# A change to a kernel

A Trainium2 kernel in Tile for eight cores. Each change is traced through the code before it is run; then its result is given, and at the end why.

## The inputs

From the reference program:

~~~python
kernel_name = 'mk_adj_ffn_d1_adj_r2_4bbfc5'
~~~

The reference program's inputs, by name, type and shape, before any split over the cores:

~~~text
x: bfloat16 [10000, 128]
adj: bfloat16 [10000, 10000]
L0_gnn_item_feat: bfloat16 [10000, 128]
L0_gnn_W_item: bfloat16 [128, 128]
L0_gnn_b_item: bfloat16 [128]
L0_gnn_W_user: bfloat16 [128, 128]
L0_gnn_b_user: bfloat16 [128]
L0_ffn_gate_w: bfloat16 [128, 8]
L0_ffn_gate_b: bfloat16 [8]
L0_ffn_w1: bfloat16 [8, 128, 512]
L0_ffn_b1: bfloat16 [8, 512]
L0_ffn_w2: bfloat16 [8, 512, 128]
L0_ffn_b2: bfloat16 [8, 128]
~~~

## The kernel

This version passes the check below. Parts that the changes do not touch are left out, as marked.

~~~python
import numpy as np
from contextlib import ExitStack
import concourse.bass as bass
import concourse.tile as tile
from concourse import mybir, masks
BF = mybir.dt.bfloat16
F32 = mybir.dt.float32
U32 = mybir.dt.uint32
I32 = mybir.dt.int32
ALU = mybir.AluOpType
ACTF = mybir.ActivationFunctionType
AX = mybir.AxisListType
N = 10000
D = 128
E = 8
F = 512
NB = 39
QW = NB * 64
TW = N - 4 * QW
CAP = 1563
S = 10
SIZES = [128] * 8 + [113] * 2
PB = [(0, 13), (13, 13), (26, 13)]
CHUNKS = [[8], [9]]
SPARSE = [[0, 1, 2, 3], [4, 5, 6, 7]]
NBK = 11
def input_shard_spec():
    return {}
def kernel(tc, ins, outs):
    nc = tc.nc
# ... lines 31 to 40 left out
    with es:
# ... lines 42 to 48 left out
        psz = ent(tc.psum_pool(name="psz", bufs=2))
        pse = ent(tc.psum_pool(name="pse", bufs=2))
        psh = ent(tc.psum_pool(name="psh", bufs=2))
        psy_p = ent(tc.psum_pool(name="psy", bufs=2))
        def rowbase(pid, s):
            if s < 8:
                return pid * 256 + (s // 2) * 2048
            return pid * 226 + 8192
        MS = tc.manual_schedule()
        MS.__enter__()
        item_sb = const.tile([128, NB, 2, 130], BF, name="item_sb")
        RAW = {}
        def load_item(j):
            b0, nb = PB[j]
            st = rawp.tile([128, 13 * 256], BF, name="ist", tag="raw")
            stv = st[:].rearrange("p (b f) -> p b f", f=256)
            for a in range(4):
                src = item[a * QW + 64 * b0 : a * QW + 64 * (b0 + nb), :].rearrange("(b r t) d -> r b (t d)", r=32, t=2)
                nc.sync.dma_start(out=stv[32 * a : 32 * a + 32, :, :], in_=src)
            IST[j] = stv
        IST = {}
        def copy_item(j):
            b0, nb = PB[j]
            nc.vector.tensor_copy(item_sb[:, b0 : b0 + nb, :, 0:128], IST[j].rearrange("p b (t d) -> p b t d", t=2))
        def load_adj(s, j):
            b0, nb = PB[j]
            R = SIZES[s]
            raw = rawp.tile([128, 4, 832], BF, name="raw", tag="raw")
            base = rowbase(pid_s, s)
            if R < 128:
                nc.gpsimd.memset(raw[:, 3, :].bitcast(F32), 0.0)
            for a in range(4):
                c0 = a * QW + 64 * b0
                if R == 128:
                    nc.sync.dma_start(
                        out=raw[32 * a : 32 * a + 32, :, :],
                        in_=adj[bass.ds(base, 256), c0 : c0 + 64 * nb].rearrange("(g c k) f -> k c g f", g=4, k=2)[s % 2],
                    )
                else:
                    nc.sync.dma_start(
                        out=raw[32 * a : 32 * a + 32, 0:3, :],
                        in_=adj[bass.ds(base, 192), c0 : c0 + 64 * nb].rearrange("(g c k) f -> k c g f", g=3, k=2)[s % 2],
                    )
                    nc.sync.dma_start(
                        out=raw[32 * a : 32 * a + 17, 3, :],
                        in_=adj[bass.ds(base + 192, 34), c0 : c0 + 64 * nb].rearrange("(c k) f -> k c f", k=2)[s % 2],
                    )
            RAW[s, j] = raw
        TT = {}
        def transp(s, j, half):
            b0, nb = PB[j]
            if half == 0:
                TT[s, j] = tp.tile([128, nb, 128, 2], BF, name="T")
            T = TT[s, j]
            g0 = 2 * half
            Tf = T[:].rearrange("p b c t -> p (b c t)").bitcast(F32).rearrange("p (b g c) -> p g b c", g=4, c=32)
            nc.vector.transpose(
                Tf[:, g0 : g0 + 2], RAW[s, j][:, g0 : g0 + 2, :].bitcast(F32).rearrange("p g (b r) -> p g b r", r=32)
            )
        wu_raw = const.tile([128, 128], BF, name="wu_raw")
        nc.gpsimd.dma_start(out=wu_raw[:], in_=ins["L0_gnn_W_user"][:, :])
        xs = const.tile([128, S, D], BF, name="xs")
# ... lines 111 to 115 left out
        wi_raw = const.tile([128, 128], BF, name="wi_raw")
        nc.gpsimd.dma_start(out=wi_raw[:], in_=ins["L0_gnn_W_item"][:, :])
        bub = const.tile([128, 2, 128], BF, name="bub")
        nc.gpsimd.dma_start(out=bub[:, 0, :], in_=ins["L0_gnn_b_user"][None, :].to_broadcast([128, 128]))
        nc.gpsimd.dma_start(out=bub[:, 1, :], in_=ins["L0_gnn_b_item"][None, :].to_broadcast([128, 128]))
        nc.gpsimd.dma_start(
            out=xs[:113, 8:10, :], in_=x[bass.ds(pid_g * 226 + 8192, 226), :].rearrange("(p k) d -> p k d", k=2)
        )
        idf = const.tile([128, 128], F32, name="idf")
        masks.make_identity(nc, idf[:])
        idb = const.tile([128, 128], BF, name="idb")
        nc.vector.tensor_copy(idb[:], idf[:])
        nc.gpsimd.memset(item_sb[:, :, :, 128:129], 1.0)
        mhalf = const.tile([128, 1], F32, name="mhalf")
        nc.gpsimd.memset(mhalf[:], -0.5)
        item_tail = const.tile([TW, 130], BF, name="item_tail")
        nc.gpsimd.memset(item_tail[:, 128:129], 1.0)
        nc.gpsimd.dma_start(out=item_tail[:, 0:128], in_=item[4 * QW : N, :])
        atail = const.tile([128, S, TW], BF, name="atail")
# ... lines 135 to 142 left out
        zrow = const.tile([1, 512], BF, name="zrow")
        nc.gpsimd.memset(zrow[:], 0.0)
        iota8 = const.tile([128, 8], F32, name="iota8")
        nc.gpsimd.iota(iota8[:], pattern=[[1, 8]], base=0, channel_multiplier=0, allow_small_or_imprecise_dtypes=True)
        gw_r = const.tile([128, 8], BF, name="gw_r")
        gb_r = const.tile([128, 8], BF, name="gb_r")
        b1r = const.tile([8, 512], BF, name="b1r")
        b2r = const.tile([8, 128], BF, name="b2r")
        mask_lt = const.tile([8, 128], F32, name="mask_lt")
        ones_bb = const.tile([128, 128], BF, name="ones_bb")
        thr = const.tile([128, 4], F32, name="thr")
        iotab = const.tile([128, NBK], F32, name="iotab")
        lt8 = const.tile([128, 8, 8], F32, name="lt8")
        b2w = const.tile([1, 8, 128], BF, name="b2w")
        xl = const.tile([128, NBK, 128], BF, name="xl")
        zx = xl[:].rearrange("p b d -> p (b d)")
        Xs = nc.dram_tensor("xs_rows", [128 * NBK, 128], BF)
        Ys = nc.dram_tensor("ys_rows", [128 * NBK, 128], F32)
        gwf = const.tile([128, 8], F32, name="gwf")
        gbf = const.tile([128, 8], F32, name="gbf")
        triu = const.tile([128, 128], BF, name="triu")
        triu_s = const.tile([128, 128], BF, name="triu_s")
        ones_b = const.tile([128, 1], BF, name="ones_b")
        ones_b1 = const.tile([1, 128], BF, name="ones_b1")
        ones_f = const.tile([8, 128], F32, name="ones_f")
        def late_consts():
            nc.gpsimd.dma_start(out=gw_r[:], in_=ins["L0_ffn_gate_w"][:, :])
            nc.gpsimd.dma_start(out=gb_r[:], in_=ins["L0_ffn_gate_b"][None, :].to_broadcast([128, 8]))
            nc.gpsimd.dma_start(out=b1r[:], in_=ins["L0_ffn_b1"][:, :])
            nc.gpsimd.dma_start(out=b2r[:], in_=ins["L0_ffn_b2"][:, :])
            nc.gpsimd.dma_start(out=mask_lt[:], in_=lt_d[bass.ds(pid_g * 8, 8), :])
            nc.gpsimd.memset(triu[:], 1.0)
            nc.gpsimd.affine_select(triu[:], triu[:], pattern=[[1, 128]], compare_op=ALU.is_ge, fill=0.0, base=0, channel_multiplier=-1)
            nc.gpsimd.tensor_tensor(out=triu_s[:], in0=triu[:], in1=idb[:], op=ALU.subtract)
            nc.gpsimd.memset(ones_b[:], 1.0)
            nc.gpsimd.memset(ones_b1[:], 1.0)
            nc.gpsimd.memset(ones_f[:], 1.0)
            nc.gpsimd.memset(ones_bb[:], 1.0)
            nc.gpsimd.iota(thr[:], pattern=[[128, 4]], base=0, channel_multiplier=0, allow_small_or_imprecise_dtypes=True)
            nc.gpsimd.iota(iotab[:], pattern=[[1, NBK]], base=0, channel_multiplier=0, allow_small_or_imprecise_dtypes=True)
            nc.gpsimd.memset(lt8[:], 1.0)
            nc.gpsimd.affine_select(lt8[:], lt8[:], pattern=[[1, 8], [-1, 8]], compare_op=ALU.is_gt, fill=0.0, base=0, channel_multiplier=0)
            nc.gpsimd.dma_start(out=b2w[:], in_=ins["L0_ffn_b2"][None, :, :])
            nc.gpsimd.memset(zx.bitcast(F32), 0.0)
            nc.gpsimd.dma_start(out=Xs[:, :].rearrange("(p b) d -> p (b d)", p=128), in_=zx)
            nc.gpsimd.tensor_copy(gwf[:], gw_r[:])
            nc.gpsimd.tensor_copy(gbf[:], gb_r[:])
        wiT = const.tile([128, 128], F32, name="wiT")
        wuT = const.tile([128, 128], F32, name="wuT")
        bif = const.tile([128, 128], F32, name="bif")
        userB = const.tile([128, S, D], F32, name="userB")
        yv = const.tile([128, S, D], F32, name="yv")
        atT = const.tile([TW, S, 128], BF, name="atT")
        def wprep(raw_w, dst):
            pt = pse.tile([128, 128], BF, name="pt", tag="pse")
            nc.tensor.transpose(pt[:], raw_w[:], idb[:])
            nc.scalar.copy(dst[:], pt[:])
        xnp = const.tile([128, 8, D], BF, name="xnp")
        rs0 = const.tile([128, S], F32, name="rs0")
        mv0 = const.tile([128, S, 2], F32, name="mv0")
        def user_ln(a, b):
            for s in range(a, b):
                st = work.tile([128, 6], F32, name="st")
                nc.vector.bn_stats(st[:], xs[:, s, :])
                nc.vector.bn_aggr(mv0[:, s, :], st[:])
            n = b - a
            nc.gpsimd.tensor_scalar_add(rs0[:, a:b], mv0[:, a:b, 1], 1e-5)
            nc.gpsimd.tensor_tensor(out=rs0[:, a:b], in0=rs0[:, a:b], in1=mhalf[:].to_broadcast([128, n]), op=ALU.pow)
        def user_xn(a, b):
            for s in range(a, b):
                nc.vector.tensor_scalar(yv[:, s, :], xs[:, s, :], mv0[:, s, 0:1], rs0[:, s : s + 1], op0=ALU.subtract, op1=ALU.mult)
        def user_t(a, b):
            n = b - a
            pt = psh.tile([128, 512], F32, name="ptx", tag="psh")
            for s in range(a, b):
                nc.tensor.transpose(pt[:, 128 * (s - a) : 128 * (s - a) + 128], yv[:, s, :], idf[:])
            xuT = hp.tile([128, 512], F32, name="xuT", tag="h")
            nc.scalar.copy(xuT[:, : 128 * n], pt[:, : 128 * n])
            return xuT
        def user_mm(a, b, xuT):
            n = b - a
            pu = psh.tile([128, 512], F32, name="pu", tag="psh")
            for s in range(a, b):
                k = 128 * (s - a)
                nc.tensor.matmul(pu[:, k : k + 128], lhsT=xuT[:, k : k + 128], rhs=wuT[:], start=True, stop=True)
            nc.vector.tensor_tensor(
                out=userB[:, a:b, :],
                in0=pu[:, : 128 * n].rearrange("p (s d) -> p s d", d=128),
                in1=bub[:, 0:1, :].to_broadcast([128, n, 128]),
                op=ALU.add,
            )
        def tails(a, b):
            ptb = pse.tile([TW, 5, 128], BF, name="ptb", tag="pse")
            for s in range(a, b):
                nc.tensor.transpose(ptb[:, s - a, : SIZES[s]], atail[: SIZES[s], s, :], idb[: SIZES[s], : SIZES[s]])
            if b == S:
                nc.scalar.copy(atT[:, a:8, :], ptb[:, : 8 - a, :])
                nc.scalar.copy(atT[:, 8:S, :113], ptb[:, 8 - a : S - a, :113])
            else:
                nc.scalar.copy(atT[:, a:b, :], ptb[:])
        x1 = const.tile([128, S, D], F32, name="x1")
        prb = const.tile([128, S], F32, name="prb")
        oh = const.tile([128, S, 8], BF, name="oh")
        ohf = const.tile([128, S, 8], F32, name="ohf")
        nc.gpsimd.memset(oh[:, 8:10, :], 0.0)
        nc.gpsimd.memset(ohf[:, 8:10, :], 0.0)
        nc.gpsimd.memset(prb[:, 8:10], 1.0)
        nc.gpsimd.memset(x1[:, 8:10, :], 0.0)
        w1 = const.tile([128, E, F], BF, name="w1")
        w2 = const.tile([128, E, 4, D], BF, name="w2")
        b1T = const.tile([128, 8, 4], F32, name="b1T")
        corr_h = const.tile([8, 128], BF, name="corr_h")
        corr_l = const.tile([8, 128], BF, name="corr_l")
        def load_w():
            for h in range(2):
                nc.sync.dma_start(out=w1[:, 4 * h : 4 * h + 4, :], in_=ins["L0_ffn_w1"][4 * h : 4 * h + 4].rearrange("e d f -> d e f"))
            for h in range(2):
                nc.sync.dma_start(
                    out=w2[:, 4 * h : 4 * h + 4], in_=ins["L0_ffn_w2"][4 * h : 4 * h + 4].rearrange("e (p c) d -> p e (c d)", c=4)
                )
        def prep_ffn():
            pt = pse.tile([128, 4, 8], BF, name="ptb1", tag="pse")
            for c in range(4):
                nc.tensor.transpose(pt[:, c, :], b1r[:].rearrange("e (p c) -> e c p", c=4)[:, c, :], idb[:8, :8])
            nc.vector.tensor_copy(b1T[:].rearrange("p e c -> p c e"), pt[:])
            b2f = const.tile([8, 128], F32, name="b2f")
            nc.vector.tensor_copy(b2f[:], b2r[:])
            h0 = const.tile([128, 32], BF, name="h0")
            nc.scalar.activation(h0[:], b1T[:].rearrange("p e c -> p (e c)"), ACTF.Relu)
            hc = const.tile([128, 8, 4, 8], BF, name="hc")
            for e in range(8):
                nc.gpsimd.tensor_scalar_mul(hc[:, e], h0[:, 4 * e : 4 * e + 4][:, :, None].to_broadcast([128, 4, 8]), -1.0)
                nc.gpsimd.memset(hc[:, e, :, e : e + 1], 0.0)
            pc = pse.tile([8, 128], F32, name="pc", tag="pse")
            for ec in range(32):
                nc.tensor.matmul(pc[:], lhsT=hc[:, ec // 4, ec % 4, :], rhs=w2[:, ec // 4, ec % 4, :], start=(ec == 0), stop=(ec == 31))
            corr = const.tile([8, 128], F32, name="corr")
            nc.vector.tensor_tensor(out=corr[:], in0=pc[:], in1=b2f[:], op=ALU.add)
            nc.vector.tensor_copy(corr_h[:], corr[:])
            nc.vector.tensor_tensor(out=corr_l[:], in0=corr[:], in1=corr_h[:], op=ALU.subtract)
        XM = {}
        OT = {}
        CI = {s: (i, c.index(s)) for i, c in enumerate(CHUNKS) for s in c}
        Z = {}
        def main(s):
            R = SIZES[s]
            z = psz.tile([128, 512], F32, name="z")
            Z[s] = z
            k = 0
            for j, (b0, nb) in enumerate(PB):
                T = TT.pop((s, j))
                for b in range(nb):
                    for t in range(2):
                        nc.tensor.matmul(
                            z[:R, 0:129], lhsT=T[:, b, :R, t], rhs=item_sb[:, b0 + b, t, 0:129], start=(j == 0 and b == 0 and t == 0), stop=False
                        )
                    k += 1
                    if k % 3 == 0 and k < 39:
                        yield
            nc.tensor.matmul(z[:R, 0:129], lhsT=atT[:, s, :R], rhs=item_tail[:, 0:129], start=False, stop=True)
        def fin_gen(ph, q0, nq):
            while guard_q:
                yield
            yield from finish(ph, q0, nq)
        def queue_ffn(s):
            ci, gi = CI[s]
            if s == CHUNKS[ci][-1]:
                ffn_q.append(ffn(ci))
            if s == 9:
                ffn_q.append(fin_gen("c", 4, 1))
                cnt_q.append(counts("c", 4, 1))
        held = [0]
        cnt_q = []
        def epilogue(s):
            R = SIZES[s]
            z = Z.pop(s)
            zs = work.tile([128, 129], F32, name="zs")
            nc.scalar.copy(zs[:R, :], z[:R, 0:129])
            yield
            pz = pse.tile([128, 256], F32, name="pz", tag="pse")
            held[0] += 1
            nc.tensor.transpose(pz[:, 0:R], zs[:R, 0:128], idf[:R, :R])
            tmp = work.tile([128, 128], F32, name="tmp")
            nc.scalar.activation(tmp[:R], bif[:R], ACTF.Identity, bias=0.0, scale=zs[:R, 128:129])
            yield
            zT = work.tile([128, 128], F32, name="zT")
            nc.scalar.copy(zT[:, :R], pz[:, 0:R])
            held[0] -= 1
            nc.gpsimd.tensor_tensor(out=tmp[:R], in0=tmp[:R], in1=userB[:R, s, :], op=ALU.add)
            yield
            pre = pse.tile([128, 256], F32, name="pre", tag="pse")
            held[0] += 1
            nc.tensor.matmul(pre[:R, 0:128], lhsT=zT[:, :R], rhs=wiT[:], start=True, stop=True)
            yield
            v = work.tile([128, 128], F32, name="v")
            nc.vector.tensor_tensor(out=v[:R], in0=pre[:R, 0:128], in1=tmp[:R], op=ALU.add)
            held[0] -= 1
            nc.vector.scalar_tensor_tensor(out=x1[:R, s, :], in0=v[:R], scalar=0.0, in1=xs[:R, s, :], op0=ALU.max, op1=ALU.add)
            st = work.tile([128, 6], F32, name="st1")
            nc.vector.bn_stats(st[:R], x1[:R, s, :])
            mv = work.tile([128, 2], F32, name="mv")
            nc.vector.bn_aggr(mv[:R], st[:R])
            yield
            yield
            rs = work.tile([128, 1], F32, name="rs")
            nc.gpsimd.tensor_scalar_add(rs[:R], mv[:R, 1:2], 1e-5)
            nc.gpsimd.tensor_tensor(out=rs[:R], in0=rs[:R], in1=mhalf[:R, 0:1], op=ALU.pow)
            yield
            yield
            xn = work.tile([128, D], F32, name="xn")
            nc.vector.tensor_scalar(xn[:R], x1[:R, s, :], mv[:R, 0:1], rs[:R, 0:1], op0=ALU.subtract, op1=ALU.mult)
            yield
            px = pse.tile([128, 256], F32, name="px", tag="pse")
            held[0] += 1
            nc.tensor.transpose(px[:, 0:R], xn[:R, :], idf[:R, :R])
            xnb = xnp[:, s, :] if s < 8 else work.tile([128, D], BF, name="xnb")
            nc.gpsimd.tensor_copy(xnb[:R], xn[:R])
            yield
            xnT = work.tile([128, 128], F32, name="xnT")
            nc.scalar.copy(xnT[:, :R], px[:, 0:R])
            held[0] -= 1
            yield
            pl = pse.tile([128, 256], F32, name="pl", tag="pse")
            held[0] += 1
            nc.tensor.matmul(pl[:R, 0:8], lhsT=xnT[:, :R], rhs=gwf[:], start=True, stop=True)
            yield
            lg = work.tile([128, 8], F32, name="lg")
            nc.vector.tensor_tensor(out=lg[:R], in0=pl[:R, 0:8], in1=gbf[:R], op=ALU.add)
            held[0] -= 1
            mx = work.tile([128, 8], F32, name="mx")
            nc.vector.max(out=mx[:R], in_=lg[:R])
            ix = work.tile([128, 8], U32, name="ix")
            nc.vector.max_index(out=ix[:R], in_max=mx[:R], in_values=lg[:R])
            ixf = work.tile([128, 1], F32, name="ixf")
            nc.vector.tensor_copy(ixf[:R], ix[:R, 0:1])
            nc.vector.tensor_scalar(oh[:R, s, :], iota8[:R], ixf[:R, 0:1], None, op0=ALU.is_equal)
            nm = work.tile([128, 1], F32, name="nm")
            nc.vector.tensor_scalar_mul(nm[:R], mx[:R, 0:1], -1.0)
            yield
            yield
            if s < 8:
                nc.scalar.activation(work.tile([128, 8], F32, name="ex")[:R], lg[:R], ACTF.Exp, bias=nm[:R, 0:1], scale=1.0, accum_out=prb[:R, s : s + 1])
                nc.gpsimd.tensor_copy(ohf[:R, s, :], oh[:R, s, :])
                for ci, gs in enumerate(SPARSE):
                    if gs[-1] == s:
                        sp_q.append(sparse(ci))
                        cnt_q.append(counts("ab"[ci], 2 * ci, 2))
                return
            Dm = work.tile([128, 8, 128], BF, name="Dm")
            for h in range(2):
                eng = nc.vector if (s == S - 1 and h == 1) else nc.gpsimd
                eng.tensor_tensor(
                    out=Dm[:R, 4 * h : 4 * h + 4, :R],
# ... lines 396 to 398 left out
                )
                yield
            yield
            ci, gi = CI[s]
            if gi == 0:
                XM[ci] = xmp.tile([128, 8, 128], BF, name="XM")
                OT[ci] = xmp.tile([8, 128], BF, name="OT")
            for hf in range(2):
                pm = psh.tile([128, 512], F32, name="pm", tag="psh")
                pmv = pm[:].rearrange("p (e t) -> p e t", e=4)
                nc.tensor.matmul(pmv[:, :, :R], lhsT=xnb[:R, :], rhs=Dm[:R, 4 * hf : 4 * hf + 4, :R], start=True, stop=True)
                nc.scalar.copy(XM[ci][:, 4 * hf : 4 * hf + 4, 128 * gi : 128 * gi + R], pmv[:, :, :R])
                yield
            po = pse.tile([8, 128], BF, name="po", tag="pse")
            held[0] += 1
            nc.tensor.transpose(po[:, :R], oh[:R, s, :], idb[:R, :R])
            yield
            nc.vector.tensor_copy(OT[ci][:, 128 * gi : 128 * gi + R], po[:, :R])
            held[0] -= 1
            queue_ffn(s)
            ex = work.tile([128, 8], F32, name="ex")
            nc.scalar.activation(ex[:R], lg[:R], ACTF.Exp, bias=nm[:R, 0:1], scale=1.0, accum_out=prb[:R, s : s + 1])
            yield
            nc.gpsimd.tensor_copy(ohf[:R, s, :], oh[:R, s, :])
        PY = {}
        ffn_q = []
        guard_q = []
        sp_q = []
        def sparse(ci):
            gs = SPARSE[ci]
            n, s0 = len(gs), gs[0]
            ohc = oh[:, s0 : s0 + n, :]
            while held[0] > 1:
                yield
            ps = pse.tile([128, 256], F32, name="ps", tag="pse")
# ... lines 434 to 436 left out
            nc.tensor.matmul(ppv, lhsT=triu[:], rhs=ohc, start=False, stop=False)
            for j in range(n):
                if j < n - 1:
                    nc.tensor.matmul(ppv[:, j + 1 :, :], lhsT=ones_bb[:], rhs=ohc[:, j : j + 1, :].to_broadcast([128, n - 1 - j, 8]), start=False, stop=False)
                nc.tensor.matmul(pct, lhsT=ones_bb[:], rhs=ohc[:, j, :], start=False, stop=(j == n - 1))
            pc = work.tile([128, 8 * n + 8], F32, name="pc_s")
            nc.vector.tensor_copy(pc[:], ps[:, 0 : 8 * n + 8])
            yield
            pr = pc[:, 0 : 8 * n].rearrange("p (s e) -> p s e", e=8)
            ct = pc[:, 8 * n : 8 * n + 8]
            V = nc.vector
            gt = work.tile([128, 8, n], F32, name="gt")
            V.tensor_tensor(out=gt[:], in0=ct[:, :, None].to_broadcast([128, 8, n]), in1=thr[:, None, :n].to_broadcast([128, 8, n]), op=ALU.is_gt)
            nb = work.tile([128, 8], F32, name="nb")
            V.tensor_reduce(out=nb[:], in_=gt[:], axis=AX.X, op=ALU.add)
            lm = work.tile([128, 8, 8], F32, name="lm")
            V.tensor_tensor(out=lm[:], in0=lt8[:], in1=nb[:, None, :].to_broadcast([128, 8, 8]), op=ALU.mult)
            bs = work.tile([128, 8], F32, name="bs")
            V.tensor_reduce(out=bs[:], in_=lm[:], axis=AX.X, op=ALU.add)
            yield
            w = work.tile([128, n, 8], F32, name="w_s")
            V.scalar_tensor_tensor(out=w[:], in0=pr, scalar=float(NBK), in1=bs[:, None, :].to_broadcast([128, n, 8]), op0=ALU.mult, op1=ALU.add)
            V.tensor_tensor(out=w[:], in0=w[:], in1=ohc, op=ALU.mult)
            m1 = work.tile([128, n], F32, name="m1")
            V.tensor_reduce(out=m1[:], in_=w[:], axis=AX.X, op=ALU.add)
            w2_ = work.tile([128, n, 8], F32, name="w_r")
            V.tensor_tensor(out=w2_[:], in0=pr, in1=ohc, op=ALU.mult)
            rk = work.tile([128, n], F32, name="rk")
            V.tensor_reduce(out=rk[:], in_=w2_[:], axis=AX.X, op=ALU.add)
            yield
            g2 = work.tile([128, n, n - 1], F32, name="g2")
            V.tensor_tensor(out=g2[:], in0=rk[:, :, None].to_broadcast([128, n, n - 1]), in1=thr[:, None, 1:n].to_broadcast([128, n, n - 1]), op=ALU.is_gt)
            kk = work.tile([128, n], F32, name="kk")
            V.tensor_reduce(out=kk[:], in_=g2[:], axis=AX.X, op=ALU.add)
            V.scalar_tensor_tensor(out=m1[:], in0=kk[:], scalar=-float(128 * NBK - 1), in1=m1[:], op0=ALU.mult, op1=ALU.add)
            ix = const.tile([128, n], I32, name=f"ix_s{ci}")
            V.tensor_scalar(ix[:], m1[:], -float(NBK), None, op0=ALU.add)
            en = work.tile([128, 8], F32, name="en")
            V.tensor_tensor(out=en[:], in0=bs[:], in1=nb[:], op=ALU.add)
            cm = work.tile([128, NBK, 8], F32, name="cm")
            V.tensor_tensor(out=cm[:], in0=iotab[:, :, None].to_broadcast([128, NBK, 8]), in1=en[:, None, :].to_broadcast([128, NBK, 8]), op=ALU.is_ge)
            ebf = work.tile([128, NBK], F32, name="ebf")
            V.tensor_reduce(out=ebf[:], in_=cm[:], axis=AX.X, op=ALU.add)
            eb = const.tile([128, NBK], I32, name=f"eb_s{ci}")
            V.tensor_scalar(eb[:], ebf[:], 7.0, None, op0=ALU.min)
            yield
            dm = []
            for j, s in enumerate(gs):
                d = nc.gpsimd.indirect_dma_start(
                    out=Xs[:, :], out_offset=bass.IndirectOffsetOnAxis(ap=ix[:, j : j + 1], axis=0), in_=xnp[:, s, :], in_offset=None
                )
                for o in dm:
                    tc.declare_no_dep(d.ins, o.ins, reason="rows of different tokens")
                dm.append(d)
            for _ in range(9):
                yield
            nc.sync.dma_start(out=xl[:].rearrange("p b d -> p (b d)"), in_=Xs[:, :].rearrange("(p b) d -> p (b d)", p=128))
            for _ in range(5):
                yield
            XT = const.tile([128, NBK, 128], BF, name="XT")
            for b0 in range(0, NBK, 8):
                k = min(8, NBK - b0)
                pt = psh.tile([128, 8, 128], BF, name="pt_s", tag="psh")
                for b in range(k):
                    nc.tensor.transpose(pt[:, b, :], xl[:, b0 + b, :], idb[:])
                nc.scalar.copy(XT[:, b0 : b0 + k, :], pt[:, :k, :])
                yield
            Yb = const.tile([128, NBK, 128], F32, name="Yb")
            pend = []
            pyb = [None]
            def second(b, h, v):
                if b % 4 == 0:
                    pyb[0] = psy_p.tile([128, 512], F32, name="py")
                    nc.tensor.matmul(pyb[0][:, :], lhsT=zrow[:, 0:128], rhs=zrow[:, :], start=True, stop=False)
                o = pyb[0][:, 128 * (b % 4) : 128 * (b % 4) + 128]
                for f in range(4):
                    nc.tensor.matmul(o, lhsT=h[:, f, :], rhs=w2[:, bass.ds(v, 1), f, :], start=False, stop=False)
                lastb = b % 4 == 3 or b == NBK - 1
                nc.tensor.matmul(o, lhsT=ones_b1[:], rhs=b2w[:, bass.ds(v, 1), :], start=False, stop=lastb)
                if lastb:
                    a = b - b % 4
                    nc.vector.tensor_copy(Yb[:, a : b + 1, :], pyb[0][:, : 128 * (b + 1 - a)].rearrange("p (b d) -> p b d", d=128))
            for b in range(NBK):
                v = nc.values_load(eb[0:1, b : b + 1], engines=[mybir.EngineType.PE, mybir.EngineType.Activation], min_val=0, max_val=7)
                ph = psh.tile([128, 4, 128], F32, name="ph", tag="psh")
                h = hp.tile([128, 4, 128], BF, name="h")
# ... lines 523 to 525 left out
                for f in range(4):
                    nc.scalar.activation(h[:, f, :], ph[:, f, :], ACTF.Relu, bias=b1T[:, bass.ds(v, 1), f], scale=1.0)
                pend.append((b, h, v))
                yield
                if len(pend) > 1:
# ... lines 531 to 544 left out
            yield from guard(gs, nc.gpsimd)
            while cnt_q:
                yield
            yield from finish("ab"[ci], 2 * ci, 2)
        def ffn(ci):
            gs = CHUNKS[ci]
            W = 128 * (len(gs) - 1) + SIZES[gs[-1]]
            py = psy_p.tile([128, 512], F32, name="py")
            nc.tensor.matmul(py[:, :256], lhsT=zrow[:, 0:128], rhs=zrow[:, :256], start=True, stop=False)
            PY[ci] = py
            pend = []
            def second(e, f, h):
                for i, s in enumerate(gs):
                    R = SIZES[s]
                    nc.tensor.matmul(py[:R, 128 * i : 128 * i + 128], lhsT=h[:, 128 * i : 128 * i + R], rhs=w2[:, e, f, :], start=False, stop=False)
            nf = 4 if len(gs) == 1 else 2
            for e in range(8):
                w1v = w1[:, e, :].rearrange("d (p c) -> d c p", c=4)
                for f0 in range(0, 4, nf):
                    ph = psh.tile([128, nf, 512 // nf], F32, name="ph", tag="psh")
                    h = hp.tile([128, nf, 512 // nf], BF, name="h")
                    for f in range(nf):
                        nc.tensor.matmul(ph[:, f, :W], lhsT=w1v[:, f0 + f, :], rhs=XM[ci][:, e, :W], start=True, stop=True)
                    for f in range(nf):
                        if f % 2:
                            nc.vector.tensor_scalar(h[:, f, :W], ph[:, f, :W], b1T[:, e, f0 + f : f0 + f + 1], 0.0, op0=ALU.add, op1=ALU.max)
                        else:
                            nc.scalar.activation(h[:, f, :W], ph[:, f, :W], ACTF.Relu, bias=b1T[:, e, f0 + f : f0 + f + 1], scale=1.0)
                        pend.append((e, f0 + f, h[:, f, :]))
                    while len(pend) > 4:
                        second(*pend.pop(0))
                    yield
# ... lines 577 to 579 left out
        def ffn_close(ci):
            gs = CHUNKS[ci]
            py = PY[ci]
            for i, s in enumerate(gs):
                R = SIZES[s]
                nc.tensor.matmul(py[:R, 128 * i : 128 * i + 128], lhsT=OT[ci][:, 128 * i : 128 * i + R], rhs=corr_h[:], start=False, stop=False)
                nc.tensor.matmul(py[:R, 128 * i : 128 * i + 128], lhsT=OT[ci][:, 128 * i : 128 * i + R], rhs=corr_l[:], start=False, stop=(i == len(gs) - 1))
            n = len(gs)
            W = n * D
            yc = yv[:, gs[0] : gs[0] + n, :]
            nc.vector.tensor_copy(yc, py[:, :W].rearrange("p (s d) -> p s d", d=D))
            guard_q.append(guard(gs, nc.gpsimd if ci == 0 else nc.vector))
        def guard(gs, ge):
            last = ge is nc.vector
            for s in gs:
                yi = yv[:, s, :]
                ng = work.tile([128, 128], F32, name="ng")
                rp = work.tile([128, 128], F32, name="rp")
                bad = work.tile([128, 128], U32, name="bad")
# ... lines 599 to 602 left out
                if not last:
                    yield
                ge.tensor_tensor(out=rp[:], in0=rp[:], in1=ng[:], op=ALU.add)
                nc.vector.tensor_scalar(bad[:], yi, 0.0, 0.0, op0=ALU.mult, op1=ALU.not_equal)
                if not last:
# ... lines 608 to 610 left out
        cum = const.tile([8, 6, 8], F32, name="cum")
        nc.vector.memset(cum[:, 0, :], 0.0)
        fins = {}
        ST = {}
        def counts(ph, q0, nq):
            s0, ns = 2 * q0, 2 * nq
            pcnt = pse.tile([1, 256], F32, name="pcnt", tag="pse")
            nc.tensor.matmul(pcnt[:, 0 : 8 * ns], lhsT=ones_b[:, 0:1], rhs=oh[:, s0 : s0 + ns, :].rearrange("p s e -> p (s e)"), start=True, stop=True)
            cnt2 = const.tile([1, nq, 2, 8], F32, name=f"cnt2_{ph}")
            nc.vector.tensor_copy(cnt2[:].rearrange("p q k e -> p (q k e)"), pcnt[:, 0 : 8 * ns])
            cnt = const.tile([1, nq * 8], F32, name=f"cnt_{ph}")
            nc.vector.tensor_tensor(out=cnt[:].rearrange("p (q e) -> p q e", e=8), in0=cnt2[:, :, 0, :], in1=cnt2[:, :, 1, :], op=ALU.add)
            call = const.tile([8, nq * 8], F32, name=f"call_{ph}")
            wgt = const.tile([128, ns], F32, name=f"wgt_{ph}")
# ... lines 625 to 632 left out
            for q in range(nq):
                nc.vector.tensor_tensor(out=cum[:, q0 + q + 1, :], in0=cum[:, q0 + q, :], in1=call[:, 8 * q : 8 * q + 8], op=ALU.add)
            yield
            while held[0] > 1:
                yield
            pp = pse.tile([128, 256], F32, name="pp", tag="pse")
# ... lines 639 to 648 left out
            pr = const.tile([128, ns, 8], F32, name=f"prr_{ph}")
            nc.vector.tensor_tensor(out=pr[:], in0=pp[:, 0 : 8 * ns].rearrange("p (s e) -> p s e", e=8), in1=ohf[:, s0 : s0 + ns, :], op=ALU.mult)
            pos = const.tile([128, ns], F32, name=f"pos_{ph}")
            nc.vector.tensor_reduce(out=pos[:], in_=pr[:], axis=AX.X, op=ALU.add)
            rp = const.tile([128, ns], F32, name=f"rprb_{ph}")
            nc.vector.reciprocal(rp[:], prb[:, s0 : s0 + ns])
            nc.vector.scalar_tensor_tensor(out=wgt[:], in0=pos[:], scalar=CAP + 0.5, in1=rp[:], op0=ALU.is_le, op1=ALU.mult)
        def finish(ph, q0, nq):
            s0, ns = 2 * q0, 2 * nq
            fin = const.tile([128, ns, D], BF, name=f"fin_{ph}")
            every = const.tile([128, 8, ns * D], BF, name="every_ab" if ph in "ab" else "every_c")
            wgt = ST[ph]
            for i in range(ns):
                nc.vector.scalar_tensor_tensor(out=fin[:, i, :], in0=yv[:, s0 + i, :], scalar=wgt[:, i : i + 1], in1=x1[:, s0 + i, :], op0=ALU.mult, op1=ALU.add)
                if nq > 1:
                    yield
            with tc.collective(replica_groups=[list(range(8))], shared_outs=[every[:]], sems=1) as cc:
                r1 = cc.sems[0]
                inc = cc.remote_dma_broadcast_einops(every[:], fin[:].rearrange("p s d -> p (s d)"), remote_sem=r1, repeat="R p f -> S p R f")
                cc.wait_inc(r1, inc, acquire=[every[:]])
            yield
            if nq > 1:
                for q in range(nq):
                    nc.sync.dma_start(
                        out=out[2048 * (q0 + q) : 2048 * (q0 + q + 1), :].rearrange("(r p k) d -> p r (k d)", r=8, k=2),
                        in_=every[:, :, 256 * q : 256 * q + 256],
                    )
            else:
                nc.sync.dma_start(out=out[8192:10000, :].rearrange("(r p k) d -> p r (k d)", r=8, k=2), in_=every[:113, :, :])
        epi_q = []
        user_q = []
        def step1(qq):
            while qq:
                try:
                    next(qq[0])
                    return True
                except StopIteration:
                    qq.pop(0)
            return False
        def step_all(qq):
            for g in list(qq):
                try:
                    next(g)
                except StopIteration:
                    qq.remove(g)
        load_item(0)
        load_adj(0, 0)
        load_item(1)
        load_adj(0, 1)
        load_item(2)
        load_adj(0, 2)
        load_w()
        user_ln(0, 8)
        late_consts()
        wprep(wu_raw, wuT)
        copy_item(0)
        transp(0, 0, 0)
        transp(0, 0, 1)
        XU = {}
        def ut(a, b):
            user_xn(a, b)
            XU[a] = user_t(a, b)
        def um(a, b):
            user_mm(a, b, XU[a])
        def wi_prep():
            wprep(wi_raw, wiT)
            nc.scalar.copy(bif[:], bub[:, 1, :])
        START = {
            0: [lambda: ut(0, 4), lambda: copy_item(1)],
            1: [lambda: um(0, 4)],
            2: [lambda: transp(0, 1, 0), lambda: ut(4, 8)],
            3: [lambda: transp(0, 1, 1)],
            4: [lambda: um(4, 8), lambda: copy_item(2)],
            5: [lambda: transp(0, 2, 0), lambda: tails(0, 5)],
            6: [lambda: transp(0, 2, 1), lambda: user_ln(8, 10)],
            8: [lambda: ut(8, 10), wi_prep],
            9: [lambda: um(8, 10)],
            10: [lambda: tails(5, 10)],
        }
        TQ = [(13 * s + 4 * j + 2 * h - 8, (s, j, h)) for s in range(1, S) for j in range(3) for h in range(2)]
        for s in range(S):
            if s + 1 < S:
                for j in range(3):
                    load_adj(s + 1, j)
            i = 0
            for _ in main(s):
                if s == 0:
                    for f in START.get(i, []):
                        f()
                while TQ and TQ[0][0] <= 13 * s + i:
                    transp(*TQ.pop(0)[1])
                step_all(epi_q)
                if held[0] < 2:
                    step1(user_q)
                if s == 1 and i == 8:
                    assert held[0] < 2
                    prep_ffn()
                step1(ffn_q)
                step1(guard_q)
                if held[0] < 2:
                    step1(cnt_q)
                step_all(sp_q)
                i += 1
            epi_q.append(epilogue(s))
        while epi_q or ffn_q or guard_q or cnt_q or sp_q:
            step_all(epi_q)
            step_all(sp_q)
            step1(ffn_q)
            step1(guard_q)
            if held[0] < 2:
                step1(cnt_q)
        MS.__exit__(None, None, None)
~~~

## The check

Each version is built for the chip and then run in the instruction-level simulator with its race detector on. The run must end, and the outputs must be finite and agree with the reference within bounds. A version can fail by a data race, a semaphore race, a deadlock, NaN or inf, wrong values, a read of memory that it has not written, or a refusal by the build. The simulator fills memory that was never written with NaN and refuses most reads of bytes that still belong to an earlier tile. Tile gives a tile its slot at its first write; tiles of one tag take their slots in the order in which the code first writes them, while other ready work may be reordered; a deadlock over slots is found when the kernel is built.

## Change 1, to the kernel above

~~~diff
--- before.py
+++ after.py
@@ -225,6 +225,9 @@
             for s in range(a, b):
                 k = 128 * (s - a)
                 nc.tensor.matmul(pu[:, k : k + 128], lhsT=xuT[:, k : k + 128], rhs=wuT[:], start=True, stop=True)
+            return pu
+        def user_add(a, b, pu):
+            n = b - a
             nc.vector.tensor_tensor(
                 out=userB[:, a:b, :],
                 in0=pu[:, : 128 * n].rearrange("p (s d) -> p s d", d=128),
@@ -253,9 +256,10 @@
         b1T = const.tile([128, 8, 4], F32, name="b1T")
         corr_h = const.tile([8, 128], BF, name="corr_h")
         corr_l = const.tile([8, 128], BF, name="corr_l")
-        def load_w():
+        def load_w1():
             for h in range(2):
                 nc.sync.dma_start(out=w1[:, 4 * h : 4 * h + 4, :], in_=ins["L0_ffn_w1"][4 * h : 4 * h + 4].rearrange("e d f -> d e f"))
+        def load_w2():
             for h in range(2):
                 nc.sync.dma_start(
                     out=w2[:, 4 * h : 4 * h + 4], in_=ins["L0_ffn_w2"][4 * h : 4 * h + 4].rearrange("e (p c) d -> p e (c d)", c=4)
@@ -264,20 +268,34 @@
             pt = pse.tile([128, 4, 8], BF, name="ptb1", tag="pse")
             for c in range(4):
                 nc.tensor.transpose(pt[:, c, :], b1r[:].rearrange("e (p c) -> e c p", c=4)[:, c, :], idb[:8, :8])
+            yield
+            yield
             nc.vector.tensor_copy(b1T[:].rearrange("p e c -> p c e"), pt[:])
+            yield
             b2f = const.tile([8, 128], F32, name="b2f")
             nc.vector.tensor_copy(b2f[:], b2r[:])
             h0 = const.tile([128, 32], BF, name="h0")
             nc.scalar.activation(h0[:], b1T[:].rearrange("p e c -> p (e c)"), ACTF.Relu)
+            yield
+            yield
             hc = const.tile([128, 8, 4, 8], BF, name="hc")
             for e in range(8):
                 nc.gpsimd.tensor_scalar_mul(hc[:, e], h0[:, 4 * e : 4 * e + 4][:, :, None].to_broadcast([128, 4, 8]), -1.0)
                 nc.gpsimd.memset(hc[:, e, :, e : e + 1], 0.0)
-            pc = pse.tile([8, 128], F32, name="pc", tag="pse")
+                if e % 2:
+                    yield
+            for _ in range(6):
+                yield
+            pcb = psy_p.tile([128, 512], F32, name="py")
+            pc = pcb[0:8, 0:128]
             for ec in range(32):
-                nc.tensor.matmul(pc[:], lhsT=hc[:, ec // 4, ec % 4, :], rhs=w2[:, ec // 4, ec % 4, :], start=(ec == 0), stop=(ec == 31))
+                if ec % 4 == 0:
+                    yield
+                nc.tensor.matmul(pc, lhsT=hc[:, ec // 4, ec % 4, :], rhs=w2[:, ec // 4, ec % 4, :], start=(ec == 0), stop=(ec == 31))
+            yield
+            yield
             corr = const.tile([8, 128], F32, name="corr")
-            nc.vector.tensor_tensor(out=corr[:], in0=pc[:], in1=b2f[:], op=ALU.add)
+            nc.vector.tensor_tensor(out=corr[:], in0=pc, in1=b2f[:], op=ALU.add)
             nc.vector.tensor_copy(corr_h[:], corr[:])
             nc.vector.tensor_tensor(out=corr_l[:], in0=corr[:], in1=corr_h[:], op=ALU.subtract)
         XM = {}
@@ -319,20 +337,28 @@
             zs = work.tile([128, 129], F32, name="zs")
             nc.scalar.copy(zs[:R, :], z[:R, 0:129])
             yield
+            yield
+            while held[0] > 1:
+                yield
             pz = pse.tile([128, 256], F32, name="pz", tag="pse")
             held[0] += 1
             nc.tensor.transpose(pz[:, 0:R], zs[:R, 0:128], idf[:R, :R])
             tmp = work.tile([128, 128], F32, name="tmp")
             nc.scalar.activation(tmp[:R], bif[:R], ACTF.Identity, bias=0.0, scale=zs[:R, 128:129])
             yield
+            yield
             zT = work.tile([128, 128], F32, name="zT")
             nc.scalar.copy(zT[:, :R], pz[:, 0:R])
             held[0] -= 1
             nc.gpsimd.tensor_tensor(out=tmp[:R], in0=tmp[:R], in1=userB[:R, s, :], op=ALU.add)
             yield
+            yield
+            while held[0] > 1:
+                yield
             pre = pse.tile([128, 256], F32, name="pre", tag="pse")
             held[0] += 1
             nc.tensor.matmul(pre[:R, 0:128], lhsT=zT[:, :R], rhs=wiT[:], start=True, stop=True)
+            yield
             yield
             v = work.tile([128, 128], F32, name="v")
             nc.vector.tensor_tensor(out=v[:R], in0=pre[:R, 0:128], in1=tmp[:R], op=ALU.add)
@@ -352,6 +378,9 @@
             xn = work.tile([128, D], F32, name="xn")
             nc.vector.tensor_scalar(xn[:R], x1[:R, s, :], mv[:R, 0:1], rs[:R, 0:1], op0=ALU.subtract, op1=ALU.mult)
             yield
+            yield
+            while held[0] > 1:
+                yield
             px = pse.tile([128, 256], F32, name="px", tag="pse")
             held[0] += 1
             nc.tensor.transpose(px[:, 0:R], xn[:R, :], idf[:R, :R])
@@ -362,9 +391,13 @@
             nc.scalar.copy(xnT[:, :R], px[:, 0:R])
             held[0] -= 1
             yield
+            yield
+            while held[0] > 1:
+                yield
             pl = pse.tile([128, 256], F32, name="pl", tag="pse")
             held[0] += 1
             nc.tensor.matmul(pl[:R, 0:8], lhsT=xnT[:, :R], rhs=gwf[:], start=True, stop=True)
+            yield
             yield
             lg = work.tile([128, 8], F32, name="lg")
             nc.vector.tensor_tensor(out=lg[:R], in0=pl[:R, 0:8], in1=gbf[:R], op=ALU.add)
@@ -409,6 +442,8 @@
                 nc.tensor.matmul(pmv[:, :, :R], lhsT=xnb[:R, :], rhs=Dm[:R, 4 * hf : 4 * hf + 4, :R], start=True, stop=True)
                 nc.scalar.copy(XM[ci][:, 4 * hf : 4 * hf + 4, 128 * gi : 128 * gi + R], pmv[:, :, :R])
                 yield
+            while held[0] > 1:
+                yield
             po = pse.tile([8, 128], BF, name="po", tag="pse")
             held[0] += 1
             nc.tensor.transpose(po[:, :R], oh[:R, s, :], idb[:R, :R])
@@ -447,36 +482,50 @@
             V = nc.vector
             gt = work.tile([128, 8, n], F32, name="gt")
             V.tensor_tensor(out=gt[:], in0=ct[:, :, None].to_broadcast([128, 8, n]), in1=thr[:, None, :n].to_broadcast([128, 8, n]), op=ALU.is_gt)
+            yield
             nb = work.tile([128, 8], F32, name="nb")
             V.tensor_reduce(out=nb[:], in_=gt[:], axis=AX.X, op=ALU.add)
+            yield
             lm = work.tile([128, 8, 8], F32, name="lm")
             V.tensor_tensor(out=lm[:], in0=lt8[:], in1=nb[:, None, :].to_broadcast([128, 8, 8]), op=ALU.mult)
+            yield
             bs = work.tile([128, 8], F32, name="bs")
             V.tensor_reduce(out=bs[:], in_=lm[:], axis=AX.X, op=ALU.add)
             yield
             w = work.tile([128, n, 8], F32, name="w_s")
             V.scalar_tensor_tensor(out=w[:], in0=pr, scalar=float(NBK), in1=bs[:, None, :].to_broadcast([128, n, 8]), op0=ALU.mult, op1=ALU.add)
+            yield
             V.tensor_tensor(out=w[:], in0=w[:], in1=ohc, op=ALU.mult)
+            yield
             m1 = work.tile([128, n], F32, name="m1")
             V.tensor_reduce(out=m1[:], in_=w[:], axis=AX.X, op=ALU.add)
+            yield
             w2_ = work.tile([128, n, 8], F32, name="w_r")
             V.tensor_tensor(out=w2_[:], in0=pr, in1=ohc, op=ALU.mult)
+            yield
             rk = work.tile([128, n], F32, name="rk")
             V.tensor_reduce(out=rk[:], in_=w2_[:], axis=AX.X, op=ALU.add)
             yield
             g2 = work.tile([128, n, n - 1], F32, name="g2")
             V.tensor_tensor(out=g2[:], in0=rk[:, :, None].to_broadcast([128, n, n - 1]), in1=thr[:, None, 1:n].to_broadcast([128, n, n - 1]), op=ALU.is_gt)
+            yield
             kk = work.tile([128, n], F32, name="kk")
             V.tensor_reduce(out=kk[:], in_=g2[:], axis=AX.X, op=ALU.add)
+            yield
             V.scalar_tensor_tensor(out=m1[:], in0=kk[:], scalar=-float(128 * NBK - 1), in1=m1[:], op0=ALU.mult, op1=ALU.add)
+            yield
             ix = const.tile([128, n], I32, name=f"ix_s{ci}")
             V.tensor_scalar(ix[:], m1[:], -float(NBK), None, op0=ALU.add)
+            yield
             en = work.tile([128, 8], F32, name="en")
             V.tensor_tensor(out=en[:], in0=bs[:], in1=nb[:], op=ALU.add)
+            yield
             cm = work.tile([128, NBK, 8], F32, name="cm")
             V.tensor_tensor(out=cm[:], in0=iotab[:, :, None].to_broadcast([128, NBK, 8]), in1=en[:, None, :].to_broadcast([128, NBK, 8]), op=ALU.is_ge)
+            yield
             ebf = work.tile([128, NBK], F32, name="ebf")
             V.tensor_reduce(out=ebf[:], in_=cm[:], axis=AX.X, op=ALU.add)
+            yield
             eb = const.tile([128, NBK], I32, name=f"eb_s{ci}")
             V.tensor_scalar(eb[:], ebf[:], 7.0, None, op0=ALU.min)
             yield
@@ -488,7 +537,7 @@
                 for o in dm:
                     tc.declare_no_dep(d.ins, o.ins, reason="rows of different tokens")
                 dm.append(d)
-            for _ in range(9):
+            for _ in range(12):
                 yield
             nc.sync.dma_start(out=xl[:].rearrange("p b d -> p (b d)"), in_=Xs[:, :].rearrange("(p b) d -> p (b d)", p=128))
             for _ in range(5):
@@ -676,7 +725,7 @@
             else:
                 nc.sync.dma_start(out=out[8192:10000, :].rearrange("(r p k) d -> p r (k d)", r=8, k=2), in_=every[:113, :, :])
         epi_q = []
-        user_q = []
+        misc_q = []
         def step1(qq):
             while qq:
                 try:
@@ -691,60 +740,71 @@
                     next(g)
                 except StopIteration:
                     qq.remove(g)
+        XU = {}
+        PU = {}
+        def ut(a, b):
+            XU[a] = user_t(a, b)
+        def um(a, b):
+            PU[a] = user_mm(a, b, XU[a])
+        def ua(a, b):
+            user_add(a, b, PU[a])
+        def wi_prep():
+            wprep(wi_raw, wiT)
+            nc.scalar.copy(bif[:], bub[:, 1, :])
         load_item(0)
         load_adj(0, 0)
         load_item(1)
         load_adj(0, 1)
         load_item(2)
         load_adj(0, 2)
-        load_w()
-        user_ln(0, 8)
-        late_consts()
+        copy_item(0)
+        user_ln(0, 4)
         wprep(wu_raw, wuT)
-        copy_item(0)
         transp(0, 0, 0)
         transp(0, 0, 1)
-        XU = {}
-        def ut(a, b):
-            user_xn(a, b)
-            XU[a] = user_t(a, b)
-        def um(a, b):
-            user_mm(a, b, XU[a])
-        def wi_prep():
-            wprep(wi_raw, wiT)
-            nc.scalar.copy(bif[:], bub[:, 1, :])
+        copy_item(1)
+        user_ln(4, 8)
+        late_consts()
         START = {
-            0: [lambda: ut(0, 4), lambda: copy_item(1)],
-            1: [lambda: um(0, 4)],
-            2: [lambda: transp(0, 1, 0), lambda: ut(4, 8)],
-            3: [lambda: transp(0, 1, 1)],
-            4: [lambda: um(4, 8), lambda: copy_item(2)],
-            5: [lambda: transp(0, 2, 0), lambda: tails(0, 5)],
-            6: [lambda: transp(0, 2, 1), lambda: user_ln(8, 10)],
-            8: [lambda: ut(8, 10), wi_prep],
-            9: [lambda: um(8, 10)],
-            10: [lambda: tails(5, 10)],
+            0: [lambda: transp(0, 1, 0)],
+            1: [lambda: transp(0, 1, 1), lambda: user_xn(0, 4)],
+            2: [lambda: copy_item(2)],
+            3: [lambda: user_xn(4, 8), lambda: user_ln(8, 10)],
+            4: [lambda: ut(0, 4)],
+            5: [lambda: tails(0, 5)],
+            6: [lambda: transp(0, 2, 0), lambda: um(0, 4)],
+            7: [lambda: transp(0, 2, 1), lambda: ut(4, 8)],
+            9: [lambda: ua(0, 4), lambda: um(4, 8)],
+            10: [lambda: user_xn(8, 10), wi_prep],
+            12: [lambda: ua(4, 8)],
+            14: [lambda: ut(8, 10)],
+            16: [lambda: um(8, 10)],
+            18: [lambda: ua(8, 10)],
+            20: [lambda: tails(5, 10)],
         }
-        TQ = [(13 * s + 4 * j + 2 * h - 8, (s, j, h)) for s in range(1, S) for j in range(3) for h in range(2)]
+        LA = 6
+        TQ = [(12 * s + 4 * j + 2 * h - LA, (s, j, h)) for s in range(1, S) for j in range(3) for h in range(2)]
         for s in range(S):
             if s + 1 < S:
                 for j in range(3):
                     load_adj(s + 1, j)
+            if s == 0:
+                load_w1()
+            if s == 1:
+                load_w2()
             i = 0
             for _ in main(s):
-                if s == 0:
-                    for f in START.get(i, []):
-                        f()
-                while TQ and TQ[0][0] <= 13 * s + i:
+                for f in START.get(12 * s + i, []):
+                    f()
+                while TQ and TQ[0][0] <= 12 * s + i:
                     transp(*TQ.pop(0)[1])
                 step_all(epi_q)
-                if held[0] < 2:
-                    step1(user_q)
-                if s == 1 and i == 8:
-                    assert held[0] < 2
-                    prep_ffn()
+                if s == 2 and i == 8:
+                    misc_q.append(prep_ffn())
                 step1(ffn_q)
                 step1(guard_q)
+                if held[0] < 2:
+                    step1(misc_q)
                 if held[0] < 2:
                     step1(cnt_q)
                 step_all(sp_q)
~~~

### Trace

1. The hunks, in order:
- `user_mm` returns `pu` (tag psh), and the add moves to `user_add`.
- `load_w` splits into `load_w1` and `load_w2`.
- `prep_ffn` becomes a generator, and `pc` moves from pse to `pcb` (pool psy, name "py").
- `epilogue` gains yields and `while held[0] > 1` guards before `pz`, `pre`, `px`, `pl` and `po`.
- `sparse` gains yields between Vector operations, and 9 idle yields become 12.
- `user_q` becomes `misc_q`.
- The prologue is reordered, START is keyed by `12 * s + i`, TQ uses 12 and `LA = 6`, and the weight loads come later.

2. Trip numbers. `main` yields at k = 3, 6, ..., 36, which is 12 yields, so i = 0..11 and position 12s+i is continuous. The START keys reach 20, which is s=1, i=8, so all of them are met.

3. Is every T complete before `TT.pop`? j=0 covers k 1..13, j=1 covers 14..26, j=2 covers 27..39. The pop of j=1 follows body i=3, and the pop of j=2 follows body i=7. For s=0, (0,0) is in the prologue, (0,1) is at 0 and 1, and (0,2) is at 6 and 7. For s=1, (1,0) is at 6 and 8, before 12; (1,1) is at 10 and 12, and the limit is 15; (1,2) is at 14 and 16, and the limit is 19. For s=9, the last half is at 108+8+2-6=112, and the limit is 115. `copy_item(1)` is in the prologue and `copy_item(2)` is at 2, before k=27. All close.

4. Slots of T and raw (their bufs lines are left out). Could `transp(1,0,0)` at 6 wait for a T whose readers come later? With two slots it would wait for the reads of T(0,1) up to k=26. Those matmuls, and the PE work before them (`um(0,4)`, `ut(4,8)`), need `yv` from Vector positions 1 and 3 and nothing behind the waiting transpose. No cycle follows. Later T tiles are first written at i=6, 10 and 2, no earlier than the old 5, 9 and 0. The raw readers follow the load order: item0, adj00, item1, adj01, item2, adj02, adj10.

5. The user path. `rs0[:, 0:4]` and `[4:8]` come from the prologue, and 8:10 from position 3. `user_xn` runs at 1, 3 and 10, and `ut` at 4, 7 and 14, so `yv` is written first. `um` runs at 6, 9 and 16, and `ua` at 9, 12 and 18. psh has two slots: `pu` of (0,4) lives from 6 to 9, and `ptx` of (4,8) at 7 is copied at once. At 9, `ua(0,4)` is emitted before the next `pu`. Two live tiles are the most. Each `xuT` is read two trips after its write. `userB[:, s]` is first read by epilogue 0, at position 16, after `ua(0,4)` at 9. Epilogues 4 and 8 are far later.

6. Other early readers. `tails(0,5)` at 5 precedes the last matmul of main(0), and `tails(5,10)` at 20 precedes main(5). `wi_prep` at 10 precedes `tmp` at 14 and the `pre` matmul at 18. `mhalf` and `idb` are emitted before `user_ln` and `wprep`. Close.

7. The epilogue by step t: zs 0, pz 2 (read at 4), pre 6 (8), rs 10, xn 12, px 14 (15), pl 17 (19), end 21 for s < 8. Two epilogues 12 trips apart overlap. At t=2 the older one holds px, so held becomes 2, and the px release comes in the next trip. At t=6 the older one holds pl, so held is 2, and pl is released next. The guards precede each allocation, and no release sits behind a guard, so the guards cannot spin for ever. Each work name (`tmp` 2..8, `mv` 8..12, `lg` 19..21) ends before the next epilogue writes it.

8. `ptb1` is not counted in `held`, yet its reader now comes two yields later and is gated by held. Could three pse tiles be live? It starts at s=2, i=8, after `step_all(epi_q)`: epilogue 1 is at t=8 (pre released) and epilogue 0 at t=20, so held=0. The misc steps at i=9 and i=10 meet t=9 and t=10 with held still 0, and the third step emits `nc.vector.tensor_copy(b1T[:]...`. No pse tile is allocated by an epilogue between. Close. `tails(5,10)` at 20 meets only `pre` of epilogue 0 and is copied at once. `ps` and `pcnt` are read in the same step as their allocation. What follows `pp` is partly left out, and the printed read comes next.

9. `pcb`. `pcb[0:8, 0:128]` is fp32 in its own bank. The start flag is only at ec=0, and the matmuls interleaved with it go to other tiles. The Trainium skill's PSUM page says a first matmul clears the bits of its own bank and quadrants, so other banks' sums stay. The generator needs about 25 steps from 32 with some skipped at held=2, so it ends near 62. Sparse(0) starts near 69 and allocates its own "py" near 109. Thus the psy slot is free, and `corr_h` exists well before `ffn_close`. The drain loop omits `misc_q`, which by then is empty. `hc` has its gpsimd writes before the PE reads.

10. Weights. `load_w2` is emitted at s=1, after the loads of s=2, whose slots need transposes no later than position 28. The w2 read is near 50. `load_w1` is emitted at s=0, and its first use is in sparse(0) near 109. The writer precedes the reader in both.

11. Sparse. The added yields only separate Vector operations on tiles that no other generator names, apart from sparse(1), which starts 48 trips later (near 117). Do `XT`, `Yb`, `xl` and `Xs` collide? Sparse(0) dispatches near 90, loads xl near 102 and runs its block loop from near 109. Sparse(1) scatters near 138 and writes XT near 155. The order stays. `b1T` was written at position 34.

12. The tail. Epilogue 8 queues ffn(0) near 135, and epilogue 9 queues ffn(1) and counts c near 147. Could `finish("c")` read `ST["c"]` too soon? Both are appended together in `queue_ffn`, and ffn(1) takes eight trips before `fin_gen`. The hidden part of counts is unchanged, and held falls to 0. Counts b is ahead in the FIFO, so `cum[:, 4]` is written. Finish c is traced before finish b; they use separate tiles `every_c` and `every_ab` and different output rows, and every core traces the same order. In psy, ffn's `py` and one `pyb` make two live at most.

13. Weighing. No fault was found. The riskiest new access is the delayed read of `ptb1`, uncounted in `held`, which closes at `if s == 2 and i == 8`, where held stays 0 for the three steps. The remaining risk is in the unprinted pool sizes and in finish c being traced before finish b. The forecast is that the check will pass.

Verdict before the run: it passes the check (chance of passing: 86 in 100).

### Result

The version passed the check.

## Why change 1 passed

A near version read memory that it had not written, or went out of bounds:

~~~text
concourse.bass_interp.WorkerFailure: Worker process crashed during simulation: 1 (exit code 1), 2 (exit code 1), 3 (exit code 1), 4 (exit code 1), 5 (exit code 1), 6 (exit code 1), 7 (exit code 1), 8 (exit code 1)
Worker 1 raised RuntimeError: Attempt to read data for sbuf tensor userB_186 (id: 39) accessed memory that's uninitialized
(The other workers' errors are in this exception's `raised`, and on stderr.)
~~~

From that version to this one:

~~~diff
--- before.py
+++ after.py
@@ -784,5 +784,5 @@
         }
         LA = 6
-        TQ = [(13 * s + 4 * j + 2 * h - LA, (s, j, h)) for s in range(1, S) for j in range(3) for h in range(2)]
+        TQ = [(12 * s + 4 * j + 2 * h - LA, (s, j, h)) for s in range(1, S) for j in range(3) for h in range(2)]
         for s in range(S):
             if s + 1 < S:
@@ -795,7 +795,7 @@
             i = 0
             for _ in main(s):
-                for f in START.get(13 * s + i, []):
+                for f in START.get(12 * s + i, []):
                     f()
-                while TQ and TQ[0][0] <= 13 * s + i:
+                while TQ and TQ[0][0] <= 12 * s + i:
                     transp(*TQ.pop(0)[1])
                 step_all(epi_q)
~~~

START now has keys up to 20, so its entries must be reached across main(0) and main(1). `main` yields only where `k % 3 == 0 and k < 39`, at k = 3 to 36: 12 yields, i = 0..11. `START.get(12 * s + i, [])` therefore visits 0..11 and then 12..23, with no gap, and every key is met once.

The near version used `13 * s + i`. Its positions are 0..11 and then 13..24, so 12 is never visited. Key 12 holds `lambda: ua(4, 8)`, the only writer of `userB[:, 4:8, :]`. The epilogue reads `in1=userB[:R, s, :]` for every s, and for s = 4 to 7 that slice was never written. The message names `userB_186` as uninitialized, which fits. It does not name the slice, but `ua(0, 4)` at 9 and `ua(8, 10)` at 18 still run, so only slots 4 to 7 stay unwritten. The other keys above 11 (14, 16, 18, 20) are reached under both strides.

In the kernel before the change, `if s == 0` and a highest key of 10 made the stride irrelevant to START, and `user_mm` did the add itself. TQ could not drop work even with 13, because `TQ[0][0] <= ...` catches up after a gap, whereas `START.get` needs equality. The deciding rule, a callback runs only if its exact key is visited, comes from the code. The rule that unwritten memory may as a rule not be read comes from the check.

The trace in hindsight. The forecast was right. Step 2 decided it: 12 yields and a continuous 12s+i; step 5 then placed `ua(4,8)` at 12.

False in step 7: "`lg` 19..21". For s = 8 and 9 the later Exp reads `lg` at step 27, still before the next epilogue's write at 31. Rough in step 11: with no held skips, sparse(0) dispatches at 87, not "near 90", loads xl at 99, not "near 102", and starts its block loop at 106, not 109 (step 10 repeats the 109). Sparse(1) scatters at 135, not 138, and writes XT at 152, not 155. The order stands. Also false in step 11: that the separated Vector operations use only tiles that no other generator names. Two of them read `ohc`, a slice of `oh`, which epilogues write and `counts` reads. It does no harm, because the four epilogues of that slice have already written it when `sparse` is queued.

Steps 4, 8 and 12 rested partly on unprinted pool sizes and lines of `counts` and `ffn`. The pass settles those doubts for the build and simulator only; a chip run is not run.

To carry over. When one-time work is keyed by an exact step number over several loop trips, count the yields per trip and confirm that the stride equals that count, so that every key is visited, above all one that is the only writer of a slice.
